# A change to a kernel

A Trainium2 kernel in raw Bass. Each change is traced through the code before it is run; then its result is given, and at the end why.

## The inputs

From the reference program:

~~~python
kernel_name = 'mk_dlrm_tower_d1_rec_r8_bdb8f2'
~~~

The reference program's inputs, by name, type and shape:

~~~text
dense_ctx: float32 [1024, 16]
ids: int32 [1024, 24]
tbl_0: float32 [125000, 16]
tbl_1: float32 [1000, 16]
tbl_2: float32 [1000, 16]
tbl_3: float32 [1000, 16]
tbl_4: float32 [1250, 16]
tbl_5: float32 [12500, 16]
tbl_6: float32 [1250, 16]
tbl_7: float32 [12500, 16]
tbl_8: float32 [125000, 16]
tbl_9: float32 [1250, 16]
tbl_10: float32 [1000, 16]
tbl_11: float32 [12500, 16]
tbl_12: float32 [12500, 16]
tbl_13: float32 [1000, 16]
tbl_14: float32 [12500, 16]
tbl_15: float32 [1250, 16]
tbl_16: float32 [1000, 16]
tbl_17: float32 [1250, 16]
tbl_18: float32 [125000, 16]
tbl_19: float32 [12500, 16]
tbl_20: float32 [125000, 16]
tbl_21: float32 [1250, 16]
tbl_22: float32 [12500, 16]
tbl_23: float32 [1000, 16]
W_top1: float32 [208, 512]
b_top1: float32 [512]
W_top2: float32 [512, 256]
b_top2: float32 [256]
W_top3: float32 [256, 1]
L0_rec_W0: float32 [576, 64]
L0_rec_W1: float32 [1536, 64]
L0_rec_W2: float32 [1536, 64]
~~~

## The kernel

This version passes the check below. Lines that stand in the diff are not repeated here, as marked.

~~~python
from contextlib import ExitStack
import numpy as np
import concourse.bass as bass
from concourse import mybir
F32 = mybir.dt.float32
F32R = mybir.dt.float32r
I32 = mybir.dt.int32
ALU = mybir.AluOpType
ACT = mybir.ActivationFunctionType
P = 128
BATCH, FEATURES, DIM, HIDDEN = 1024, 24, 16, 64
TILES = BATCH // P
CHUNK = 512
PAIR = 2 * CHUNK
# ... lines 15 to 27 stand in the diff
def dlrm_cin_tower(nc, ids, tables, w0, w0_mirror, w1, w2, top1, top1_bias, top2, top2_bias, top3,
                   dense_t, identity, select_h, same_sample, out):
    with ExitStack() as ctx:
        def sb(name, shape, dtype=F32):
            return ctx.enter_context(nc.sbuf_tensor(name, shape, dtype))
        def ps(name, shape):
            return ctx.enter_context(nc.psum_tensor(name, shape, F32))
        def sem(name):
            return ctx.enter_context(nc.semaphore(name))
        x0_rows = nc.dram_tensor("x0_rows", [TILES, (FEATURES + FB) * DIM, P], F32, kind="Internal").ap()
        x0_groups = nc.dram_tensor("x0_groups", [TILES, P, DIM, FEATURES], F32, kind="Internal").ap()
        x0_f = x0_rows.rearrange("s (f d) b -> s f (d b)", d=DIM)
        ids_all = sb("ids_all", [P, TILES, FEATURES], I32)
        ids_tile = sb("ids_tile", [P, FEATURES], I32)
        embedded = sb("embedded", [P, FEATURES * DIM])
        x0_t = sb("x0_t", [P, NI, P])
        x0_by_f = sb("x0_by_f", [P, 2, NI, PAIR])
        x0_by_g = sb("x0_by_g", [P, 2, NI, PAIR])
        x1_split = sb("x1_split", [P, 2, PAIR], F32R)
        products = sb("products", [P, RING, NI, PAIR])
        embedded_df = sb("embedded_df", [P, DIM, FEATURES])
# ... lines 49 to 87 stand in the diff
        x0_stored = sem("x0_stored")
        by_f_loaded = [sem("by_f_loaded_0"), sem("by_f_loaded_1")]
        by_g_loaded = [sem("by_g_loaded_0"), sem("by_g_loaded_1")]
        x0_grouped = sem("x0_grouped")
        w0_ready = sem("w0_ready")
        select_ready = sem("select_ready")
        squares_made = sem("squares_made")
        x1_made = sem("x1_made")
        x1_high = sem("x1_high")
        x1_low = sem("x1_low")
        x1_spread = sem("x1_spread")
# ... lines 99 to 159 stand in the diff
                nc.gpsimd.tensor_copy(ids_tile[:], ids_all[:, s, :]).then_inc(ids_ready, 1)
                pool.wait_ge(ids_ready, s + 1)
                pool.sem_inc(pool_passed, 1)
            def gather(features):
                for f in features:
# ... lines 165 to 171 stand in the diff
                pool.wait_ge(x1_high, 4 * s + 2 * c + 2)
                pool.wait_ge(x1_low, 4 * s + 2 * c + 2)
                done = 7 * s + 3 * c
                if not (isinstance(s, int) and s + c == 0):
                    pool.wait_ge(z1_step, done)
# ... lines 177 to 204 stand in the diff
                sum_d(s - 1, 1)
                gather(range(half, FEATURES))
                sum_d(s, 0)
            sum_d(TILES - 2, 1)
            sum_d(TILES - 1, 0)
            sum_d(TILES - 1, 1)
# ... lines 211 to 218 stand in the diff
                pe.wait_ge(squares_made, 2 * s + c + 1)
                for i in range(NI):
                    for u in range(2):
                        mm = nc.tensor.matmul(x1_ps[u * HIDDEN:(u + 1) * HIDDEN, :], w0_sb[:, i, :],
                                              x0_by_g[:, c, i, u * CHUNK:(u + 1) * CHUNK],
                                              start=(i == 0), stop=(i == NI - 1))
                mm.then_inc(x1_made, 1)
            def spread_x1(s, c, j):
                n = 8 * s + 4 * c + j
                if not (isinstance(s, int) and n < 2):
                    pe.wait_ge(products_made, n - 1)
                if j == 0:
                    pe.wait_ge(x1_high, 4 * s + 2 * c + 2)
                    pe.wait_ge(x1_low, 4 * s + 2 * c + 2)
                for u in range(2):
                    cols = slice(u * CHUNK, (u + 1) * CHUNK)
                    mm = nc.tensor.matmul(x1_by_h[:, j % 2, cols], select[:, j, :], x1_split[:, c, cols],
                                          start=True, stop=True)
                mm.then_inc(x1_spread, 1)
            def layer2(s, c, j):
                pe.wait_ge(products_made, 8 * s + 4 * c + j + 1)
                if j == 0 and not (isinstance(s, int) and 2 * s + c == 0):
                    pe.wait_ge(x2_copied, 4 * s + 2 * c)
                for i in range(NI):
                    for u in range(2):
                        mm = nc.tensor.matmul(x2_ps[u * HIDDEN:(u + 1) * HIDDEN, :], w1_sb[:, j, i, :],
# ... lines 245 to 255 stand in the diff
                columns = x2[:].rearrange("r (g b) d -> r g (b d)", b=GROUP)
# ... lines 257 to 371 stand in the diff
                dve.wait_ge(by_f_loaded[c], 48 * s + 48)
                dve.wait_ge(by_g_loaded[c], 48 * s + 48)
                nc.vector.tensor_tensor(x0_by_g[:, c], x0_by_f[:, c], x0_by_g[:, c],
                                        ALU.mult).then_inc(squares_made, 1)
            def product(s, c, j):
                n = 8 * s + 4 * c + j
                dve.wait_ge(x1_spread, n + 1)
                if not (isinstance(s, int) and n < RING):
                    dve.wait_ge(products_used, n + 1 - RING)
                spread = x1_by_h[:, j % 2, :].unsqueeze(1).broadcast_to([P, NI, PAIR])
                nc.vector.tensor_tensor(products[:, j % RING], x0_by_f[:, c], spread,
                                        ALU.mult).then_inc(products_made, 1)
            def low_part(s, c):
                dve.wait_ge(x1_high, 4 * s + 2 * c + 2)
                for u in range(2):
                    here, there = slice(u * HIDDEN, (u + 1) * HIDDEN), slice((1 - u) * HIDDEN, (2 - u) * HIDDEN)
# ... lines 388 to 395 stand in the diff
                product(s, c, 2)
# ... lines 397 to 424 stand in the diff
                act.wait_ge(x1_made, 2 * s + c + 1)
                if not (isinstance(s, int) and s == 0):
                    act.wait_ge(z1_step, 7 * s - 4 + 4 * c)
                    act.wait_ge(x1_spread, 8 * s - 4 + 4 * c)
                for u in range(2):
                    rows, cols = slice(u * HIDDEN, (u + 1) * HIDDEN), slice(u * CHUNK, (u + 1) * CHUNK)
                    nc.scalar.activation(x1_split[rows, c, cols], x1_ps[rows, :],
                                         ACT.Copy).then_inc(x1_high, 1)
# ... lines 433 to 535 stand in the diff
    for j in range(NJ):
        for h in range(HB):
            select_h[:, HB * j + h, j, h, :] = 1.0
    same_sample = np.repeat(np.eye(GROUP, dtype=np.float32), DIM, axis=0)
    return identity, select_h.reshape(P, NJ, P), same_sample
def kernel(**inputs):
    import concourse.bacc as bacc
    from concourse.bass_utils import run_bass_kernel_spmd
    x = {k: np.asarray(v) for k, v in inputs.items()}
    identity, select_h, same_sample = constants()
    w0 = x["L0_rec_W0"].reshape(FEATURES, FEATURES, HIDDEN)
    w0_rows = np.stack([np.roll(w0, -FB * i, axis=1)[FB * i:FB * i + FB, 0:HB] for i in range(NI)])
    w0_back = np.stack([np.roll(w0, -FB * i, axis=0)[0:HB, FB * i:FB * i + FB] for i in range(NI)])
    w0_back[:, 0:FB] = 0.0
    arrays = {
        "ids": x["ids"].reshape(TILES, P, FEATURES),
        "w0": w0_rows.transpose(2, 1, 0, 3).reshape(P, NI, HIDDEN),
        "w0_mirror": w0_back.transpose(1, 2, 0, 3).reshape(P, NI, HIDDEN),
        "w1": x["L0_rec_W1"].reshape(NI, FB, NJ, HB, HIDDEN).transpose(3, 1, 2, 0, 4).reshape(P, NJ, NI, HIDDEN),
        "w2": x["L0_rec_W2"].reshape(2, HALF_F, HIDDEN, HIDDEN).transpose(0, 2, 1, 3).reshape(P, HALF_F, HIDDEN),
        "top1": x["W_top1"], "top1_bias": x["b_top1"].reshape(M1, P).T,
        "top2": x["W_top2"], "top2_bias": x["b_top2"].reshape(M2, P).T,
        "top3": x["W_top3"].reshape(M2, P).T, "dense_t": x["dense_ctx"].T,
        "identity": identity, "select_h": select_h, "same_sample": same_sample,
    }
    names = [f"tbl_{f}" for f in range(FEATURES)]
    arrays.update({n: x[n] for n in names})
    arrays = {f"in_{k}": np.ascontiguousarray(v) for k, v in arrays.items()}
    nc = bacc.Bacc("TRN2", target_bir_lowering=False, num_devices=1)
    aps = {k[3:]: nc.dram_tensor(k, v.shape, mybir.dt.from_np(v.dtype), kind="ExternalInput").ap()
           for k, v in arrays.items()}
    out = nc.dram_tensor("out_y", (BATCH, 1), F32, kind="ExternalOutput").ap()
    dlrm_cin_tower(nc, aps["ids"], [aps[n] for n in names], aps["w0"], aps["w0_mirror"], aps["w1"],
                   aps["w2"], aps["top1"], aps["top1_bias"], aps["top2"], aps["top2_bias"], aps["top3"],
                   aps["dense_t"], aps["identity"], aps["select_h"], aps["same_sample"], out)
    result = run_bass_kernel_spmd(nc, [arrays], core_ids=[0])
    return result.results[0]["out_y"]
~~~

## The check

Each version is built for the chip and then run in the instruction-level simulator with its race detector on. The run must end, and the outputs must be finite and agree with the reference within bounds. A version can fail by a data race, a semaphore race, a deadlock, NaN or inf, wrong values, a read of memory that it has not written, or a refusal by the build. The simulator fills memory that was never written with NaN and refuses most reads of bytes that still belong to an earlier tile.

## Change 1, to the kernel above

~~~diff
--- before.py
+++ after.py
@@ -15,13 +15,14 @@
 COLUMNS = DIM * P
 FB, HB = 8, 16
 NI, NJ = FEATURES // FB, HIDDEN // HB
-RING = 2
+RING = 4
 GROUP = P // DIM
 GROUPS = P // GROUP
 BATCHES = 4
 PER_BATCH = GROUPS // BATCHES
 HALF_F = FEATURES // 2
-SLOTS = HALF_F + 1
+BLOCK = (HALF_F + 1) * GROUP
+HALF = TILES // 2
 TOP1, TOP2 = 512, 256
 N_DENSE = 16
 M1, M2 = TOP1 // P, TOP2 // P
@@ -49,39 +50,38 @@
         x2 = sb("x2", [HIDDEN, P, DIM])
         grouped_x2 = sb("grouped_x2", [P, GROUPS, HIDDEN])
         grouped_x0 = sb("grouped_x0", [P, GROUPS, FEATURES])
-        block_x0 = sb("block_x0", [P, GROUPS, 2, SLOTS, GROUP])
-        inter = sb("inter", [P, SLOTS, BATCH])
+        block_x0 = sb("block_x0", [P, GROUPS, 1 + FEATURES, GROUP])
+        inter = sb("inter", [P, HALF_F, CHUNK])
+        z23 = sb("z23", [P, BATCH])
         z1_a = sb("z1_a", [P, CHUNK])
-        z1_b = sb("z1_b", [P, 2 * P])
-        z1_c = sb("z1_c", [P, P])
         z1 = sb("z1", [P, BATCH])
+        z1_dense = sb("z1_dense", [HIDDEN + N_DENSE, BATCH])
+        upper = sb("upper", [HIDDEN, CHUNK])
         w0_sb = sb("w0_sb", [P, NI, HIDDEN])
-        w0_mirror_sb = sb("w0_mirror_sb", [P, NI, HIDDEN])
         w1_sb = sb("w1_sb", [P, NJ, NI, HIDDEN])
         w2_sb = sb("w2_sb", [P, HALF_F, HIDDEN])
-        top1_z1 = sb("top1_z1", [P, TOP1])
+        top1_z1_dense = sb("top1_z1_dense", [HIDDEN + N_DENSE, TOP1])
         top1_z23 = sb("top1_z23", [P, TOP1])
-        top1_dense = sb("top1_dense", [N_DENSE, TOP1])
         top2_sb = sb("top2_sb", [P, M1, TOP2])
         top3_sb = sb("top3_sb", [P, M2])
         bias1 = sb("bias1", [P, M1])
         bias2 = sb("bias2", [P, M2])
-        dense_sb = sb("dense_sb", [N_DENSE, BATCH])
         ident = sb("ident", [P, P])
-        select_f32 = sb("select_f32", [P, NJ, P])
         select = sb("select", [P, NJ, P], F32R)
         sample_mask = sb("sample_mask", [P, GROUP])
-        y_row = sb("y_row", [1, BATCH])
+        hidden1 = sb("hidden1", [P, M1, CHUNK])
+        hidden2 = sb("hidden2", [P, M2, CHUNK])
         x1_by_h = ps("x1_by_h", [P, 2, PAIR])
         x1_ps = ps("x1_ps", [P, CHUNK])
         x2_ps = ps("x2_ps", [P, CHUNK])
         group_ps = ps("group_ps", [P, 2, CHUNK])
-        spare = x0_by_f[:].rearrange("p a b c -> p (a b c)")
-        hidden1 = spare[:, 0:M1 * BATCH].rearrange("p (m b) -> p m b", m=M1)
-        hidden2 = spare[:, M1 * BATCH:(M1 + M2) * BATCH].rearrange("p (m b) -> p m b", m=M2)
+        select_f32 = hidden1[:, 0, :].rearrange("p (j q) -> p j q", j=NJ)
+        w0_mirror_sb = hidden2[:, 0, 0:NI * HIDDEN].rearrange("p (i o) -> p i o", i=NI)
+        y_row = hidden1[0:1, 0, :]
+        ids_loaded = sem("ids_loaded")
         loaded = sem("loaded")
-        gathered = sem("gathered")
         ids_ready = sem("ids_ready")
+        gathered = [sem(f"gathered_{i}") for i in range(NI)]
         x0_transposed = sem("x0_transposed")
         x0_t_copied = sem("x0_t_copied")
         x0_permuted = sem("x0_permuted")
@@ -99,61 +99,88 @@
         products_made = sem("products_made")
         products_used = sem("products_used")
         x2_copied = sem("x2_copied")
-        group_made = sem("group_made")
-        group_copied = sem("group_copied")
         block_ready = sem("block_ready")
         z1_step = sem("z1_step")
-        z3_made = sem("z3_made")
-        z3_copied = sem("z3_copied")
-        mlp_made = sem("mlp_made")
-        mlp_copied = sem("mlp_copied")
+        step_made = sem("step_made")
+        step_copied = sem("step_copied")
+        z1_moved, z1_added = sem("z1_moved"), sem("z1_added")
+        z3_moved, z3_added = sem("z3_moved"), sem("z3_added")
         stored = sem("stored")
         pe_passed, pool_passed = sem("pe_passed"), sem("pool_passed")
-        N_LOADS = 16
-        LOADED = 16 * 17
+        USUAL = (("T0", "T1"), ("T2",), ("T3",), ("I0", "I1"), ("I2",), ("I3",))
+        PLANS = {5: (("T0", "T1"), ("Z", "T2"), ("T3",), ("I0", "I1", "A0"), ("A1", "I2"), ("A2", "I3")),
+                 6: (("T0", "T1", "A3"), ("T2",), ("T3", "B0"), ("I0", "I1"), ("B1", "I2"), ("I3", "Y")),
+                 7: (("T0", "T1"), ("T2",), ("T3",), ("I0", "I1"), ("I2", "I3"), ()),
+                 8: (("T0", "T1", "T2", "T3", "I0", "I1", "I2", "I3",
+                      "Z", "A0", "A1", "A2", "A3", "B0", "B1", "Y"),)}
+        STEP = {}
+        for t in sorted(PLANS):
+            for name in (name for place in PLANS[t] for name in place):
+                STEP[t, name] = 2 * BATCHES * (min(PLANS) - 1) + len(STEP)
+        def step_number(t, name):
+            if (isinstance(t, int) and t in PLANS):
+                return STEP[t, name]
+            return 2 * BATCHES * (t - 1) + int(name[1]) + (BATCHES if name[0] == "I" else 0)
+        def step_bank(t, name):
+            number = step_number(t, name) if isinstance(t, int) else int(name[1])
+            return group_ps[:, number % 2, :]
+        def steps_at(t, place):
+            if isinstance(t, int) and t in PLANS:
+                return PLANS[t][place]
+            return () if isinstance(t, int) and t == 0 else USUAL[place]
+        LOADED = 16 * 15
         block = ctx.enter_context(nc.Block())
         @block.sync
         def _(sp):
+            sp.dma_start(ids_all[:], ids.rearrange("s p f -> p s f")).then_inc(ids_loaded, 16)
             for dst, src in (
-                (ids_all[:], ids.rearrange("s p f -> p s f")),
-                (ident[:], identity), (w0_sb[:], w0), (w0_mirror_sb[:], w0_mirror),
-                (select_f32[:], select_h), (w1_sb[:], w1), (sample_mask[:], same_sample),
-                (w2_sb[:], w2), (top1_z1[0:HIDDEN, :], top1[0:HIDDEN, :]),
-                (top1_z1[HIDDEN:P, :], top1[0:HIDDEN, :]),
+                (ident[:], identity), (w0_sb[:], w0), (w0_mirror_sb, w0_mirror),
+                (select_f32, select_h), (w1_sb[:], w1), (sample_mask[:], same_sample),
+                (w2_sb[:], w2), (top1_z1_dense[0:HIDDEN, :], top1[0:HIDDEN, :]),
                 (top1_z23[:], top1[HIDDEN:3 * HIDDEN, :]),
-                (top1_dense[:], top1[3 * HIDDEN:3 * HIDDEN + N_DENSE, :]),
+                (top1_z1_dense[HIDDEN:, :], top1[3 * HIDDEN:, :]),
                 (top2_sb[:], top2.rearrange("(k p) n -> p k n", p=P)), (top3_sb[:], top3),
-                (bias1[:], top1_bias), (bias2[:], top2_bias), (dense_sb[:], dense_t),
+                (bias1[:], top1_bias), (bias2[:], top2_bias), (z1_dense[HIDDEN:, :], dense_t),
             ):
                 sp.dma_start(dst, src).then_inc(loaded, 16)
-            def tile(s, first=False):
-                sp.wait_ge(x0_t_copied, s + 1)
-                sp.wait_ge(x0_permuted, s + 1)
+            def load_by_f(s, c, i):
+                sp.dma_start(x0_by_f[:, c, i, :],
+                             x0_f[s, FB * i:FB * i + FB, c * PAIR:(c + 1) * PAIR].unsqueeze(0)
+                             .broadcast_to([HB, FB, PAIR])).then_inc(by_f_loaded[c], 16)
+            def load_by_g(s, c, i):
+                sp.dma_start(x0_by_g[:, c, i, :],
+                             x0_f[s, FB * i:FB * i + HB, c * PAIR:(c + 1) * PAIR].unsqueeze(1)
+                             .broadcast_to([HB, FB, PAIR])).then_inc(by_g_loaded[c], 16)
+            for i in range(NI):
+                sp.wait_ge(x0_t_copied, i + 1)
+                sp.dma_start(x0_rows[0, i * P:(i + 1) * P, :], x0_t[:, i, :]).then_inc(x0_stored, 16)
+                if i == 0:
+                    sp.dma_start(x0_rows[0, FEATURES * DIM:, :], x0_t[:, 0, :]).then_inc(x0_stored, 16)
+                sp.wait_ge(x0_stored, 32 + 16 * i)
+                load_by_f(0, 0, i)
+                if i >= 1:
+                    load_by_g(0, 0, i - 1)
+            load_by_g(0, 0, NI - 1)
+            for i in range(NI):
+                load_by_f(0, 1, i)
+                load_by_g(0, 1, i)
+            sp.wait_ge(x0_permuted, 1)
+            sp.dma_start(x0_groups[0], embedded_df[:]).then_inc(x0_stored, 16)
+            with sp.Fori(1, TILES) as s:
+                sp.wait_ge(x0_t_copied, s + NI)
                 sp.dma_start(x0_rows[s, 0:FEATURES * DIM, :].rearrange("(i p) b -> p i b", p=P),
                              x0_t[:]).then_inc(x0_stored, 16)
                 sp.dma_start(x0_rows[s, FEATURES * DIM:, :], x0_t[:, 0, :]).then_inc(x0_stored, 16)
+                sp.wait_ge(x0_permuted, s + 1)
                 sp.dma_start(x0_groups[s], embedded_df[:]).then_inc(x0_stored, 16)
-                sp.wait_ge(x0_stored, 48 * s + 48)
+                sp.wait_ge(x0_stored, 48 * s + 80)
                 for c in range(2):
-                    cols = slice(c * PAIR, (c + 1) * PAIR)
-                    if not first:
-                        sp.wait_ge(x1_made, 2 * s - 1 + c)
+                    sp.wait_ge(x1_made, 2 * s - 1 + c)
                     for i in range(NI):
-                        sp.dma_start(x0_by_g[:, c, i, :],
-                                     x0_f[s, FB * i:FB * i + HB, cols].unsqueeze(1).broadcast_to([HB, FB, PAIR])
-                                     ).then_inc(by_g_loaded[c], 16)
-                    if not first:
-                        sp.wait_ge(products_made, 8 * s - 4 + 4 * c)
+                        load_by_g(s, c, i)
+                    sp.wait_ge(products_made, 8 * s - 4 + 4 * c)
                     for i in range(NI):
-                        sp.dma_start(x0_by_f[:, c, i, :],
-                                     x0_f[s, FB * i:FB * i + FB, cols].unsqueeze(0).broadcast_to([HB, FB, PAIR])
-                                     ).then_inc(by_f_loaded[c], 16)
-            tile(0, first=True)
-            with sp.Fori(1, TILES) as s:
-                tile(s)
-            sp.wait_ge(mlp_copied, 2 * M1 + 2 * M2 + 2)
-            sp.dma_start(out.rearrange("b o -> o b"), y_row[:]).then_inc(stored, 16)
-            sp.wait_ge(stored, 16)
+                        load_by_f(s, c, i)
         @block.gpsimd
         def _(pool):
             def copy_ids(s):
@@ -165,7 +192,7 @@
                     nc.gpsimd.indirect_dma_start(
                         out=embedded[:, f * DIM:(f + 1) * DIM], out_offset=None, in_=tables[f],
                         in_offset=bass.IndirectOffsetOnAxis(ap=ids_tile[:, f:f + 1], axis=0),
-                    ).then_inc(gathered, 16)
+                    ).then_inc(gathered[f // FB], 16)
             def sum_d(s, c):
                 part = x1_split[:, c, :].bitcast(F32)
                 total = z1[:, bass.ts(s, P)]
@@ -177,28 +204,28 @@
                 nc.gpsimd.tensor_tensor(z1_a[:], part[:, 0:CHUNK], part[:, CHUNK:PAIR],
                                         ALU.add).then_inc(z1_step, 1)
                 pool.wait_ge(z1_step, done + 1)
-                nc.gpsimd.tensor_tensor(z1_b[:], z1_a[:, 0:2 * P], z1_a[:, 2 * P:4 * P],
+                nc.gpsimd.tensor_tensor(z1_a[:, 0:2 * P], z1_a[:, 0:2 * P], z1_a[:, 2 * P:4 * P],
                                         ALU.add).then_inc(z1_step, 1)
                 pool.wait_ge(z1_step, done + 2)
                 if c == 0:
-                    nc.gpsimd.tensor_tensor(total, z1_b[:, 0:P], z1_b[:, P:2 * P],
+                    nc.gpsimd.tensor_tensor(total, z1_a[:, 0:P], z1_a[:, P:2 * P],
                                             ALU.add).then_inc(z1_step, 1)
                 else:
-                    nc.gpsimd.tensor_tensor(z1_c[:], z1_b[:, 0:P], z1_b[:, P:2 * P],
+                    nc.gpsimd.tensor_tensor(z1_a[:, 0:P], z1_a[:, 0:P], z1_a[:, P:2 * P],
                                             ALU.add).then_inc(z1_step, 1)
                     pool.wait_ge(z1_step, done + 3)
-                    nc.gpsimd.tensor_tensor(total, total, z1_c[:], ALU.add).then_inc(z1_step, 1)
+                    nc.gpsimd.tensor_tensor(total, total, z1_a[:, 0:P], ALU.add).then_inc(z1_step, 1)
             half = FEATURES // 2
-            pool.wait_ge(loaded, LOADED)
+            pool.wait_ge(ids_loaded, 16)
             copy_ids(0)
             gather(range(FEATURES))
-            pool.wait_ge(x0_transposed, 1)
+            pool.wait_ge(x0_transposed, NI)
             pool.wait_ge(x0_permuted, 1)
             copy_ids(1)
             gather(range(FEATURES))
             sum_d(0, 0)
             with pool.Fori(1, TILES - 1) as s:
-                pool.wait_ge(x0_transposed, s + 1)
+                pool.wait_ge(x0_transposed, s + NI)
                 pool.wait_ge(x0_permuted, s + 1)
                 copy_ids(s + 1)
                 gather(range(half))
@@ -211,8 +238,8 @@
         @block.tensor
         def _(pe):
             def transpose_x0(s):
-                pe.wait_ge(gathered, 16 * FEATURES * s + 16 * FEATURES)
                 for i in range(NI):
+                    pe.wait_ge(gathered[i], 16 * FB * s + 16 * FB)
                     mm = nc.tensor.transpose(x1_ps[:, i * P:(i + 1) * P], embedded[:, i * P:(i + 1) * P], ident[:])
                 mm.then_inc(x0_transposed, 1)
             def layer1(s, c):
@@ -245,11 +272,7 @@
                                               products[:, j % RING, i, u * CHUNK:(u + 1) * CHUNK],
                                               start=(j == 0 and i == 0), stop=(j == NJ - 1 and i == NI - 1))
                 mm.then_inc(products_used, 1)
-            def group_bank(s, m):
-                pe.wait_ge(group_copied, 8 * s + m + 1)
-                return group_ps[:, m % 2, :]
-            def transpose_groups(s, k):
-                bank = group_bank(s, k)
+            def transpose_groups(bank, s, k):
                 if k == 0:
                     pe.wait_ge(x2_copied, 4 * s + 4)
                 pe.sem_inc(pe_passed, 1)
@@ -257,115 +280,114 @@
                 for n in range(PER_BATCH):
                     mm = nc.tensor.transpose(bank[:, n * HIDDEN:(n + 1) * HIDDEN],
                                              columns[:, k * PER_BATCH + n, :], ident[0:HIDDEN, 0:HIDDEN])
-                mm.then_inc(group_made, 1)
-            def interact_groups(s, k):
-                bank = group_bank(s, BATCHES + k)
+                return mm
+            def interact_groups(bank, s, k):
                 pe.wait_ge(block_ready, 8 * s + 9)
-                width = SLOTS * GROUP
                 for n in range(PER_BATCH):
                     g = k * PER_BATCH + n
-                    for half in range(2):
-                        mm = nc.tensor.matmul(bank[half * HIDDEN:(half + 1) * HIDDEN, n * width:(n + 1) * width],
-                                              grouped_x2[:, g, :],
-                                              block_x0[:, g, half, :, :],
-                                              start=True, stop=True)
-                mm.then_inc(group_made, 1)
-            def tile(s, first=False, last=False):
-                spread_x1(s, 0, 2)
+                    nc.tensor.matmul(bank[0:HIDDEN, n * BLOCK:(n + 1) * BLOCK],
+                                     grouped_x2[:, g, :], block_x0[:, g, 0:1 + HALF_F, :],
+                                     start=True, stop=True)
+                    mm = nc.tensor.matmul(bank[HIDDEN:P, n * BLOCK + GROUP:(n + 1) * BLOCK],
+                                          grouped_x2[:, g, :], block_x0[:, g, 1 + HALF_F:, :],
+                                          start=True, stop=True)
+                return mm
+            def sum_z3(bank, u):
+                pe.wait_ge(step_copied, STEP[5 if u == 0 else 8, "Z"] + (1 if u == 0 else 2))
+                for t in range(HALF_F):
+                    half = t % 2
+                    mm = nc.tensor.matmul(bank[half * HIDDEN:(half + 1) * HIDDEN, :], w2_sb[:, t, :],
+                                          inter[:, t, :], start=(t < 2), stop=(t >= HALF_F - 2))
+                return mm
+            def mlp1(bank, u, m):
+                cols, units = slice(u * CHUNK, (u + 1) * CHUNK), slice(m * P, (m + 1) * P)
+                pe.wait_ge(z1_added, u + 1)
+                nc.tensor.matmul(bank, top1_z1_dense[:, units], z1_dense[:, cols], start=True, stop=False)
+                pe.wait_ge(z3_added, u + 1)
+                return nc.tensor.matmul(bank, top1_z23[:, units], z23[:, cols], start=False, stop=True)
+            def mlp2(bank, t, m):
+                pe.wait_ge(step_copied, STEP[t, "A3"] + 3)
+                for k in range(M1):
+                    mm = nc.tensor.matmul(bank, top2_sb[:, k, m * P:(m + 1) * P], hidden1[:, k, :],
+                                          start=(k == 0), stop=(k == M1 - 1))
+                return mm
+            def mlp3(bank, t):
+                pe.wait_ge(step_copied, STEP[t, "B1"] + 3)
+                for k in range(M2):
+                    mm = nc.tensor.matmul(bank[0:1, :], top3_sb[:, k:k + 1], hidden2[:, k, :],
+                                          start=(k == 0), stop=(k == M2 - 1))
+                return mm
+            def steps(t, place):
+                for name in steps_at(t, place):
+                    number, bank = step_number(t, name), step_bank(t, name)
+                    pe.wait_ge(step_copied, number + 1)
+                    if isinstance(t, int) and (t, "Z") in STEP and number == STEP[t, "Z"] + 2:
+                        pe.wait_ge(z3_added, 1 if t == 5 else 2)
+                    u, m = (1 if isinstance(t, int) and t == 8 else 0), int(name[1:] or 0)
+                    if name[0] == "T":
+                        mm = transpose_groups(bank, t - 1, m)
+                    elif name[0] == "I":
+                        mm = interact_groups(bank, t - 1, m)
+                    elif name == "Z":
+                        mm = sum_z3(bank, u)
+                    elif name[0] == "A":
+                        mm = mlp1(bank, u, m)
+                    elif name[0] == "B":
+                        mm = mlp2(bank, 8 if t == 8 else 6, m)
+                    else:
+                        mm = mlp3(bank, t)
+                    mm.then_inc(step_made, 1)
+            def tile(s, last=False):
+                if not last:
+                    transpose_x0(s + 1)
                 layer2(s, 0, 0)
-                if not last:
-                    transpose_x0(s + 1)
-                if not first:
-                    transpose_groups(s - 1, 0)
-                    transpose_groups(s - 1, 1)
                 spread_x1(s, 0, 3)
+                if not last:
+                    pe.wait_ge(x0_t_copied, s + 1 + NI)
+                layer1(s, 1)
+                steps(s, 0)
                 layer2(s, 0, 1)
-                if not last:
-                    pe.wait_ge(x0_t_copied, s + 2)
-                layer1(s, 1)
-                if not first:
-                    transpose_groups(s - 1, 2)
-                    transpose_groups(s - 1, 3)
+                steps(s, 1)
+                spread_x1(s, 1, 0)
                 layer2(s, 0, 2)
-                spread_x1(s, 1, 0)
                 spread_x1(s, 1, 1)
                 layer2(s, 0, 3)
                 spread_x1(s, 1, 2)
+                steps(s, 2)
                 layer2(s, 1, 0)
-                if not first:
-                    interact_groups(s - 1, 0)
-                    interact_groups(s - 1, 1)
                 spread_x1(s, 1, 3)
+                if not last:
+                    layer1(s + 1, 0)
+                steps(s, 3)
                 layer2(s, 1, 1)
-                if not last:
-                    layer1(s + 1, 0)
+                steps(s, 4)
+                if not last:
+                    spread_x1(s + 1, 0, 0)
                 layer2(s, 1, 2)
-                if not first:
-                    interact_groups(s - 1, 2)
-                if not last:
-                    spread_x1(s + 1, 0, 0)
+                if not last:
                     spread_x1(s + 1, 0, 1)
                 layer2(s, 1, 3)
-                if not first:
-                    interact_groups(s - 1, 3)
+                if not last:
+                    spread_x1(s + 1, 0, 2)
+                steps(s, 5)
             pe.wait_ge(loaded, LOADED)
-            transpose_x0(0)
+            for i, bank in enumerate((x1_ps, x2_ps, group_ps[:, 0, :])):
+                pe.wait_ge(gathered[i], 16 * FB)
+                nc.tensor.transpose(bank[:, 0:P], embedded[:, i * P:(i + 1) * P], ident[:]
+                                    ).then_inc(x0_transposed, 1)
             pe.wait_ge(w0_ready, 1)
             pe.wait_ge(select_ready, 1)
-            pe.wait_ge(x0_t_copied, 1)
+            pe.wait_ge(x0_t_copied, NI)
             layer1(0, 0)
-            spread_x1(0, 0, 0)
-            spread_x1(0, 0, 1)
-            tile(0, first=True)
-            with pe.Fori(1, TILES - 1) as s:
+            for j in range(NJ - 1):
+                spread_x1(0, 0, j)
+            tile(0)
+            with pe.Fori(1, HALF + 1) as s:
                 tile(s)
-            tile(TILES - 1, last=True)
-            for k in range(BATCHES):
-                transpose_groups(TILES - 1, k)
-            for k in range(BATCHES):
-                interact_groups(TILES - 1, k)
-            pe.wait_ge(group_copied, 8 * TILES + 2)
-            for t in range(HALF_F):
-                for u in range(2):
-                    mm = nc.tensor.matmul(x2_ps[u * HIDDEN:(u + 1) * HIDDEN, :], w2_sb[:, t, :],
-                                          inter[:, 1 + t, u * CHUNK:(u + 1) * CHUNK],
-                                          start=(t == 0), stop=(t == HALF_F - 1))
-            mm.then_inc(z3_made, 1)
-            def bank(n):
-                if n >= 4:
-                    pe.wait_ge(mlp_copied, n - 3)
-                return x1_by_h[:, (n // 2) % 2, (n % 2) * CHUNK:(n % 2 + 1) * CHUNK]
-            pe.wait_ge(z1_step, 7 * TILES)
-            pe.wait_ge(z3_copied, 2)
-            n = 0
-            for u in range(2):
-                cols = slice(u * CHUNK, (u + 1) * CHUNK)
-                for m in range(M1):
-                    to, units = bank(n), slice(m * P, (m + 1) * P)
-                    nc.tensor.matmul(to, top1_z1[:, units], z1[:, cols], start=True, stop=False)
-                    nc.tensor.matmul(to, top1_dense[:, units], dense_sb[:, cols], start=False, stop=False)
-                    nc.tensor.matmul(to, top1_z23[:, units], inter[:, 0, cols],
-                                     start=False, stop=True).then_inc(mlp_made, 1)
-                    n += 1
-            for u in range(2):
-                cols = slice(u * CHUNK, (u + 1) * CHUNK)
-                pe.wait_ge(mlp_copied, M1 * (u + 1))
-                for m in range(M2):
-                    to, units = bank(n), slice(m * P, (m + 1) * P)
-                    for k in range(M1):
-                        mm = nc.tensor.matmul(to, top2_sb[:, k, units], hidden1[:, k, cols],
-                                              start=(k == 0), stop=(k == M1 - 1))
-                    mm.then_inc(mlp_made, 1)
-                    n += 1
-            for u in range(2):
-                cols = slice(u * CHUNK, (u + 1) * CHUNK)
-                to = bank(n)
-                pe.wait_ge(mlp_copied, 2 * M1 + M2 * (u + 1))
-                for k in range(M2):
-                    mm = nc.tensor.matmul(to[0:1, :], top3_sb[:, k:k + 1], hidden2[:, k, cols],
-                                          start=(k == 0), stop=(k == M2 - 1))
-                mm.then_inc(mlp_made, 1)
-                n += 1
+            tile(5)
+            tile(6)
+            tile(7, last=True)
+            steps(8, 0)
         @block.vector
         def _(dve):
             def square(s, c):
@@ -388,8 +410,20 @@
                     cols = slice(u * CHUNK, (u + 1) * CHUNK)
                     nc.vector.tensor_tensor(x1_split[there, c, cols], x1_ps[here, :], x1_split[here, c, cols],
                                             ALU.subtract).then_inc(x1_low, 1)
-            def pair(s, c, nxt):
+            def add_z1(u):
+                cols = slice(u * CHUNK, (u + 1) * CHUNK)
+                dve.wait_ge(z1_moved, u + 1)
+                nc.vector.tensor_tensor(z1_dense[0:HIDDEN, cols], z1[0:HIDDEN, cols], upper[:],
+                                        ALU.add).then_inc(z1_added, 1)
+            def add_z3(u):
+                bank = step_bank(8 if u else 5, "Z")
+                dve.wait_ge(z3_moved, u + 1)
+                nc.vector.tensor_tensor(z23[HIDDEN:P, u * CHUNK:(u + 1) * CHUNK], bank[0:HIDDEN, :], upper[:],
+                                        ALU.add).then_inc(z3_added, 1)
+            def pair(s, c, nxt, mlp=False):
                 product(s, c, 0)
+                if mlp:
+                    add_z1(0)
                 product(s, c, 1)
                 if nxt is not None:
                     square(*nxt)
@@ -397,28 +431,36 @@
                 if nxt is not None:
                     low_part(*nxt)
                 product(s, c, 3)
+                if mlp:
+                    add_z3(0)
             dve.wait_ge(loaded, LOADED)
             nc.vector.tensor_tensor(w0_sb[HIDDEN:P], w0_sb[HIDDEN:P], w0_mirror_sb[HIDDEN:P],
                                     ALU.add).then_inc(w0_ready, 1)
-            nc.vector.tensor_copy(select[:], select_f32[:]).then_inc(select_ready, 1)
+            nc.vector.tensor_copy(select[:], select_f32).then_inc(select_ready, 1)
             square(0, 0)
             low_part(0, 0)
             pair(0, 0, (0, 1))
             pair(0, 1, (1, 0))
-            with dve.Fori(1, TILES - 1) as s:
+            with dve.Fori(1, HALF + 1) as s:
                 pair(s, 0, (s, 1))
                 pair(s, 1, (s + 1, 0))
-            pair(TILES - 1, 0, (TILES - 1, 1))
-            pair(TILES - 1, 1, None)
+            pair(5, 0, (5, 1), mlp=True)
+            pair(5, 1, (6, 0))
+            pair(6, 0, (6, 1))
+            pair(6, 1, (7, 0))
+            pair(7, 0, (7, 1))
+            pair(7, 1, None)
+            add_z1(1)
+            add_z3(1)
         @block.scalar
         def _(act):
             def copy_x0(s):
-                act.wait_ge(gathered, 16 * FEATURES * s + 16 * FEATURES)
-                if not (isinstance(s, int) and s == 0):
-                    act.wait_ge(x0_stored, 48 * s)
+                for i in range(NI):
+                    act.wait_ge(gathered[i], 16 * FB * s + 16 * FB)
+                act.wait_ge(x0_stored, 48 * s + 32)
                 nc.scalar.activation(embedded_df[:], embedded[:].rearrange("p (f d) -> p d f", d=DIM),
                                      ACT.Copy).then_inc(x0_permuted, 1)
-                act.wait_ge(x0_transposed, s + 1)
+                act.wait_ge(x0_transposed, s + NI)
                 nc.scalar.activation(x0_t[:], x1_ps[:, 0:NI * P].rearrange("p (i b) -> p i b", i=NI),
                                      ACT.Copy).then_inc(x0_t_copied, 1)
             def high_part(s, c):
@@ -433,103 +475,111 @@
             def copy_x2(s, c):
                 act.wait_ge(products_used, 8 * s + 4 * c + 4)
                 if c == 0 and not (isinstance(s, int) and s == 0):
-                    act.wait_ge(group_made, 8 * s - 4)
+                    act.wait_ge(step_made, step_number(s, "T2") + 1)
                 for u in range(2):
                     d0, dims = 8 * c + 4 * u, CHUNK // P
                     nc.scalar.activation(x2[:, :, d0:d0 + dims].rearrange("r b d -> r d b"),
                                          x2_ps[u * HIDDEN:(u + 1) * HIDDEN, :].rearrange("r (d b) -> r d b", d=dims),
                                          ACT.Copy).then_inc(x2_copied, 1)
-            def copy_grouped(s, k):
-                act.wait_ge(group_made, 8 * s + k + 1)
-                nc.scalar.activation(grouped_x2[:, k * PER_BATCH:(k + 1) * PER_BATCH, :],
-                                     group_ps[:, k % 2, 0:PER_BATCH * HIDDEN].rearrange(
-                                         "p (n r) -> p n r", n=PER_BATCH),
-                                     ACT.Copy).then_inc(group_copied, 1)
             def block_diagonal(s, samples):
                 act.wait_ge(x0_grouped, 16 * s + 16)
                 for b in samples:
-                    for half in range(2):
-                        ins = nc.scalar.activation(
-                            block_x0[:, :, half, 1:SLOTS, b],
-                            grouped_x0[:, :, half * HALF_F:(half + 1) * HALF_F],
-                            ACT.Copy, scale=sample_mask[:, b:b + 1])
-                    ins.then_inc(block_ready, 1)
+                    nc.scalar.activation(block_x0[:, :, 1:, b], grouped_x0[:], ACT.Copy,
+                                         scale=sample_mask[:, b:b + 1]).then_inc(block_ready, 1)
             def load_groups(s, first=False):
-                act.wait_ge(x0_stored, 48 * s + 48)
+                act.wait_ge(x0_stored, 48 * s + 80)
                 if not first:
                     act.wait_ge(block_ready, 8 * s + 1)
                 act.dma_start(grouped_x0[:], x0_groups[s].rearrange("(g b) d f -> (b d) g f", b=GROUP)
                               ).then_inc(x0_grouped, 16)
-            def copy_interactions(s, k):
-                act.wait_ge(group_made, 8 * s + BATCHES + k + 1)
-                samples = inter[:, :, bass.ds(s * P + k * PER_BATCH * GROUP, PER_BATCH * GROUP)]
+            def copy_groups(bank, s, k):
+                return nc.scalar.activation(grouped_x2[:, k * PER_BATCH:(k + 1) * PER_BATCH, :],
+                                            bank[:, 0:PER_BATCH * HIDDEN].rearrange(
+                                                "p (n r) -> p n r", n=PER_BATCH), ACT.Copy)
+            def copy_interactions(bank, s, k):
+                first = k * PER_BATCH * GROUP
+                in_half = s % HALF if isinstance(s, int) else s
+                block = bank[:, 0:PER_BATCH * BLOCK].rearrange("p (n t b) -> p t n b", n=PER_BATCH, b=GROUP)
                 nc.scalar.activation(
-                    samples.rearrange("p t (n b) -> p t n b", n=PER_BATCH),
-                    group_ps[:, k % 2, 0:PER_BATCH * SLOTS * GROUP].rearrange(
-                        "p (n t b) -> p t n b", n=PER_BATCH, t=SLOTS),
-                    ACT.Copy).then_inc(group_copied, 1)
+                    z23[0:HIDDEN, bass.ds(s * P + first, PER_BATCH * GROUP)].rearrange(
+                        "p (n b) -> p n b", n=PER_BATCH), block[0:HIDDEN, 0], ACT.Copy)
+                return nc.scalar.activation(
+                    inter[:, :, bass.ds(in_half * P + first, PER_BATCH * GROUP)].rearrange(
+                        "p t (n b) -> p t n b", n=PER_BATCH), block[:, 1:], ACT.Copy)
+            def move_z1(u):
+                act.wait_ge(z1_step, 7 * HALF * (u + 1))
+                nc.scalar.activation(upper[:], z1[HIDDEN:P, u * CHUNK:(u + 1) * CHUNK],
+                                     ACT.Copy).then_inc(z1_moved, 1)
+            def move_z3(bank, u):
+                act.wait_ge(z1_added, u + 1)
+                act_moved = nc.scalar.activation(upper[:], bank[HIDDEN:P, :], ACT.Copy)
+                act_moved.then_inc(z3_moved, 1)
+                act.wait_ge(z3_moved, u + 1)
+                return act.sem_inc(step_copied, 1)
+            def relu(to, bank, bias, m):
+                return nc.scalar.activation(to[:, m, :], bank, ACT.Relu, bias=bias[:, m:m + 1])
+            def copies(t, place):
+                for name in steps_at(t, place):
+                    number, bank = step_number(t, name), step_bank(t, name)
+                    act.wait_ge(step_made, number + 1)
+                    u, m = (1 if isinstance(t, int) and t == 8 else 0), int(name[1:] or 0)
+                    if name[0] == "T":
+                        copy_groups(bank, t - 1, m).then_inc(step_copied, 1)
+                    elif name[0] == "I":
+                        copy_interactions(bank, t - 1, m).then_inc(step_copied, 1)
+                    elif name == "Z":
+                        move_z3(bank, u)
+                    elif name[0] == "A":
+                        relu(hidden1, bank, bias1, m).then_inc(step_copied, 1)
+                    elif name[0] == "B":
+                        relu(hidden2, bank, bias2, m).then_inc(step_copied, 1)
+                    else:
+                        nc.scalar.activation(y_row, bank[0:1, :], ACT.Copy).then_inc(step_copied, 1)
+                        act.wait_ge(step_copied, number + 3)
+                        act.dma_start(out.rearrange("b o -> o b")[:, u * CHUNK:(u + 1) * CHUNK], y_row
+                                      ).then_inc(stored, 16)
             def tile(s, first=False, last=False):
                 if not last:
                     copy_x0(s + 1)
+                if isinstance(s, int) and s == 5:
+                    move_z1(0)
+                high_part(s, 1)
+                copies(s, 0)
+                copies(s, 1)
                 if not first:
-                    copy_grouped(s - 1, 0)
-                    copy_grouped(s - 1, 1)
-                high_part(s, 1)
-                if not first:
-                    copy_grouped(s - 1, 2)
-                    copy_grouped(s - 1, 3)
                     block_diagonal(s - 1, range(GROUP // 2))
                 copy_x2(s, 0)
+                copies(s, 2)
                 if not first:
                     block_diagonal(s - 1, range(GROUP // 2, GROUP))
                 load_groups(s, first)
-                if not first:
-                    copy_interactions(s - 1, 0)
-                    copy_interactions(s - 1, 1)
                 if not last:
                     high_part(s + 1, 0)
-                if not first:
-                    copy_interactions(s - 1, 2)
+                copies(s, 3)
+                copies(s, 4)
+                if last:
+                    block_diagonal(s, range(GROUP))
+                    move_z1(1)
                 copy_x2(s, 1)
-                if not first:
-                    copy_interactions(s - 1, 3)
+                copies(s, 5)
             act.wait_ge(loaded, LOADED)
-            act.sem_inc(group_copied, 2)
-            for half in range(2):
-                ins = nc.scalar.activation(block_x0[:, :, half, 0, :],
-                                           sample_mask[:].unsqueeze(1).broadcast_to([P, GROUPS, GROUP]), ACT.Copy)
-            ins.then_inc(block_ready, 1)
-            copy_x0(0)
+            act.sem_inc(step_copied, 2)
+            nc.scalar.activation(block_x0[:, :, 0, :], sample_mask[:].unsqueeze(1).broadcast_to([P, GROUPS, GROUP]),
+                                 ACT.Copy).then_inc(block_ready, 1)
+            for i, bank in enumerate((x1_ps, x2_ps, group_ps[:, 0, :])):
+                act.wait_ge(x0_transposed, i + 1)
+                nc.scalar.activation(x0_t[:, i, :], bank[:, 0:P], ACT.Copy).then_inc(x0_t_copied, 1)
+            nc.scalar.activation(embedded_df[:], embedded[:].rearrange("p (f d) -> p d f", d=DIM),
+                                 ACT.Copy).then_inc(x0_permuted, 1)
             high_part(0, 0)
             tile(0, first=True)
-            with act.Fori(1, TILES - 1) as s:
+            with act.Fori(1, HALF + 1) as s:
                 tile(s)
-            tile(TILES - 1, last=True)
-            for k in range(BATCHES):
-                copy_grouped(TILES - 1, k)
-            block_diagonal(TILES - 1, range(GROUP))
-            for k in range(BATCHES):
-                copy_interactions(TILES - 1, k)
-            act.wait_ge(z3_made, 1)
-            for u in range(2):
-                nc.scalar.activation(inter[HIDDEN:P, 0, u * CHUNK:(u + 1) * CHUNK],
-                                     x2_ps[u * HIDDEN:(u + 1) * HIDDEN, :], ACT.Copy).then_inc(z3_copied, 1)
-            n = 0
-            act.wait_ge(products_made, 8 * TILES)
-            for hidden, bias, count in ((hidden1, bias1, M1), (hidden2, bias2, M2)):
-                for u in range(2):
-                    for m in range(count):
-                        bank = x1_by_h[:, (n // 2) % 2, (n % 2) * CHUNK:(n % 2 + 1) * CHUNK]
-                        act.wait_ge(mlp_made, n + 1)
-                        nc.scalar.activation(hidden[:, m, u * CHUNK:(u + 1) * CHUNK], bank, ACT.Relu,
-                                             bias=bias[:, m:m + 1]).then_inc(mlp_copied, 1)
-                        n += 1
-            for u in range(2):
-                bank = x1_by_h[:, (n // 2) % 2, (n % 2) * CHUNK:(n % 2 + 1) * CHUNK]
-                act.wait_ge(mlp_made, n + 1)
-                nc.scalar.activation(y_row[:, u * CHUNK:(u + 1) * CHUNK], bank[0:1, :],
-                                     ACT.Copy).then_inc(mlp_copied, 1)
-                n += 1
+            tile(5)
+            tile(6)
+            tile(7, last=True)
+            copies(8, 0)
+            act.wait_ge(stored, 32)
 def constants():
     identity = np.eye(P, dtype=np.float32)
     select_h = np.zeros((2, HIDDEN, NJ, HB, FB), np.float32)
~~~

### Trace

1. The diff, in order.
   - Constants: RING 2→4, BLOCK = 13*8 = 104, HALF = 4.
   - Buffers: `products` grows. `block_x0`, `inter`, `z23`, `z1_dense`, `upper`, `hidden1` and `hidden2` are resized or new. `select_f32`, `w0_mirror_sb` and `y_row` become aliases.
   - Semaphores: `ids_loaded`, `gathered[3]`, `step_made`/`step_copied`, `z1_moved`/`z1_added`, `z3_moved`/`z3_added`.
   - USUAL, PLANS and `step_number` number the steps that use the two `group_ps` banks.
   - SP: per-block start for tile 0 and new `x0_stored` counts.
   - Pool: `z1_a` is reused in place and the x0_transposed counts shift by NI - 1.
   - PE: new order in `tile`, transposes placed by `steps`, MLP in the same banks.
   - DVE: `add_z1`, `add_z3`.
   - ACT: `copies`, `move_z1`, `move_z3`, output DMAs, and a new wait in `copy_x2`.

2. Space, bytes per partition.
   - ids and embedded and x0_t: 768+96+1536+1536 = 3936.
   - by_f and by_g 49152 → 53088. x1_split 8192 → 61280. products 4*3*1024*4 = 49152 → 110432.
   - embedded_df 1536, x2 8192, grouped_x2 4096, grouped_x0 1536, block_x0 12800 → 138592.
   - inter 24576, z23 4096, z1_a 2048, z1 4096, z1_dense 4096, upper 2048 → 179552.
   - w0, w1, w2 6912 → 186464. top1 pair 4096, top2 4096, top3 8, biases 24 → 194688.
   - ident 512, select 2048, mask 32 → 197280. hidden1 8192, hidden2 4096 → 209568.
   - The Trainium skill's SBUF page gives about 208 KiB usable. This leaves about 3,200, so it fits. PSUM is 4+1+1+2 = 8 banks.

3. Load counts. The `loaded` list has 15 entries and LOADED = 16*15. Tile 0 issues four row stores (64) plus the group store (80). Each later tile adds 48, so `48 * s + 80` is exact. `copy_x0(s)` waits 48s+32, which is all of tile s-1. By_g block 2 of tile 0 reads features 16..31, and the mirror rows 24..31 were stored at i=0. Closed.

4. Start on PE and ACT. Three transposes use x1_ps, x2_ps and group bank 0. ACT copies each after `x0_transposed` i+1, and PE waits `x0_t_copied, NI` before reusing x1_ps. The `embedded_df` copy has no gathered wait of its own, but x0_transposed 3 follows PE's waits on all three gathered semaphores. Tile s+1 raises x0_transposed to s+1+NI, matching Pool's wait.

5. Does `transpose_x0(s + 1)`, now at the head of `tile`, overwrite x1_ps too early? The `spread_x1(s, 0, 0)` issued earlier waited x1_high and x1_low 4s+2, so both readers are done. `layer1(s, 1)` then waits `x0_t_copied, s + 1 + NI`. Closed.

6. Step numbers. Loop t=1..4 gives 8(t-1)+k. t=5 starts at 32: T0 32, T1 33, Z 34, T2 35, T3 36. t=6 is 44..55, t=7 is 56..63, t=8 is 64..79. `step_copied` is primed by 2, so `number + 1` means step number-2 has been copied: two banks, correct. Z's lower half is read by DVE, and step Z+2 waits z3_added. I0 needs only T0's copied groups, and I3 needs T3, two or more steps back. Closed.

7. x2 is read by the transposes and written by `copy_x2`. Do all four readers precede the overwrite?
   - T_k of tile s-1 reads `columns[:, k * PER_BATCH + n, :]`: samples 32k..32k+31, all 16 d.
   - `copy_x2(s, 0)` writes `x2[:, :, d0:d0 + dims]`: all 128 samples, d 0..7.
   - The old wait was `group_made, 8 * s - 4`, meaning four transposes of tile s-1. The new one is `act.wait_ge(step_made, step_number(s, "T2") + 1)`.
   - For s=1: step_number(1,"T2") = 2, so ACT waits step_made 3: T0, T1, T2. T3 is number 3 and raises the count to 4.
   - The other wait is `products_used, 8 * s + 4 * c + 4` = 12, which is `layer2(1, 0, 3)`.
   - PE order in tile 1: `layer2(s, 0, 3)`, `spread_x1(s, 1, 2)`, then `steps(s, 2)`, which is T3. The wait on layer2 therefore does not cover T3 either.

8. Could another line order T3 before the copy? ACT's program is `copies(s, 0)`, `copies(s, 1)`, `block_diagonal`, `copy_x2(s, 0)`, then `copies(s, 2)`. The only wait on T3's step_made comes inside `copies(s, 2)`, after the overwrite. T3's own waits are `step_copied, number + 1` = 4 (T1 copied) and, only when k == 0, x2_copied; nothing holds the copy back. The reverse order is not fixed either. T3 of tile 0, samples 96..127, and the ACT write of tile 1's d 0..7 to the same x2 bytes have no order between them. When T3 comes second it transposes mixed tiles, giving wrong sums.

9. Middle and last trips. s=4: wait 27, T3 number 27 needs 28. s=5: T2 35, wait 36, T3 36 needs 37, again in place 2. s=7: T2 58, wait 59, T3 59 needs 60; place 2 again. The gap holds for every tile 1..7.

10. Remaining places.
    - Ring of 4: product n waits used n-3, which is right. Deadlock: `spread_x1(s, 1, 1)` needs product(s,0,3), hence low_part(s,1), hence layer1(s,1), issued earlier on PE. At s=5 `add_z1(0)` needs z1_step 28, met by sum_d(3,1) from Pool's trip 4. No cycle found.
    - Operands: `add_z3` has two inputs at partition 0 with only one in PSUM. Interaction outputs end at column 416 of 512.
    - `y_row` is hidden1[0:1,0,:]. Its DMA is issued at step 55, and relu A0 at step 73 rewrites it. `stored` is waited only at the end. A later ACT DMA, load_groups(7), is waited in between. The DMA page says a later descriptor's completion implies that an earlier one on the same engine and queue has finished reading, so this is a weaker second suspicion.

11. Weighing. The x2 overwrite against T3 is unordered on every tile from 1 and is met first, in tile 1. It is a read/write conflict in SBUF that the race detector should report before outputs are compared. The possible wrong values are its consequence, and the y_row reuse comes far later. The forecast is a data race.

Verdict before the run: it fails with a data race (chance of passing: 4 in 100).

### Result

The version failed with a data race.

~~~text
RaceCondition: Single-core race (core 0)
WRITE(x2) without proper synchronization with prior op READ(x2) which is PE instruction #148, but this WRITE is only synchronized with PE instructions through #145.
Prior Instruction I-772 :  PE Matmult out=[dt.float32@group_ps_set+512:[[1024, 128], [1, 64]]] in=[dt.float32@ident_set:[[128, 64], [1, 64]], dt.float32@x2_set+1536:[[2048, 64], [1, 128]]] start_tensor_calc=True stop_tensor_calc=True is_transpose=True tile_size=(64, 128) tile_position=(0, 0) 
Current Instruction I-1900 : ACT Activation wait:S[step_made]>=R[Activation_tmp_1883] out=[dt.float32@x2_set:[[2048, 64], [1, 4], [16, 128]]] in=[dt.float32@x2_ps_set:[[512, 64], [1, 512]], 0, 1, 0] func=ActivationFunctionType.Copy  update:S[x2_copied]++1
~~~

## Trying a fix

Steps 7 to 9 found this. The message's READ I-772 at x2_set+1536 is sample 96, the first transpose of T3, in bank 1; WRITE I-1900 is copy_x2's u=0 half, waiting step_made for T2. The wait must name T3. Step 10's y_row reuse also needs a wait on its reader.

~~~diff
--- before.py
+++ after.py
@@ -476,5 +476,5 @@
                 act.wait_ge(products_used, 8 * s + 4 * c + 4)
                 if c == 0 and not (isinstance(s, int) and s == 0):
-                    act.wait_ge(step_made, step_number(s, "T2") + 1)
+                    act.wait_ge(step_made, step_number(s, "T3") + 1)
                 for u in range(2):
                     d0, dims = 8 * c + 4 * u, CHUNK // P
@@ -579,4 +579,5 @@
             tile(6)
             tile(7, last=True)
+            act.wait_ge(stored, 16)
             copies(8, 0)
             act.wait_ge(stored, 32)
~~~

ACT now waits for all four readers of x2. T3 precedes layer2(s, 1, 0) on PE and needs only copies from places 0 and 1; at t=5 its z3_added follows Z in place 1, so no cycle appears. Waiting stored 16 protects y_row before relu A0; its DMA is already issued. No space changes. A hidden fault in the large reordering remains the main risk. Chance of passing: 80 in 100.

The patched version passed the check.

The run confirms that waiting for T3 removes the reported race, and no deadlock appeared; nothing ran on a chip. This cures the fault and gives up the overlap of `copy_x2(s, 0)` with T3. Moving `copies(s, 2)` ahead of `copy_x2(s, 0)` would also order them. The cause's "also needs a wait" is unproven: `load_groups(7)`, already waited for, likely orders the `y_row` read, and no run tested `stored` alone.

## Why change 1 failed

One engine's write over bytes of a shared buffer that another engine reads earlier must wait until the last of those reads has completed. Waiting for T2 and for the layer 2 matmuls counts PE work issued before T3, and neither says anything of T3. The rule comes from the Trainium skill's architecture page: engines run independently unless a semaphore orders them. Before the change, `group_made, 8 * s - 4` counted all four transposes. A chip could transpose mixed tiles (not run).

The trace in hindsight. The forecast before the first run was right, and step 7 decided it; step 8 found no other ordering line. Recounted, the 209568 bytes, T3 numbers 27, 36 and 59, and `x0_stored` 80 hold. The result confirms the pair of accesses. Step 10's weaker doubt, `y_row` rewritten by A0, is closed in the patched version by the wait on `stored`, but no run shows that it was a fault.

To carry over. When a change splits or moves a group of reads and retargets the overwriter's semaphore wait, check that some wait before the overwrite covers the last reader of the buffer. A wait that counts only work issued before that reader does not cover it.
